# A change to a kernel

A Trainium2 kernel in raw Bass. Each change is traced through the code before it is run; then its result is given, and at the end why.

## The inputs

From the reference program:

~~~python
kernel_name = 'mk_vit_tower_postln_d2_tok_img768_r4_590d81'
~~~

The reference program's inputs, by name, type and shape:

~~~text
x: float32 [32, 96, 96, 3]
L0_tok_W_proj: float32 [768, 192]
L0_tok_b_proj: float32 [192]
L0_tok_cls_token: float32 [1, 1, 192]
L0_tok_pos_embedding: float32 [37, 192]
L0_attn_U_Q: float32 [96, 192]
L0_attn_V_Q: float32 [192, 96]
L0_attn_U_K: float32 [96, 192]
L0_attn_V_K: float32 [192, 96]
L0_attn_U_V: float32 [96, 192]
L0_attn_V_V: float32 [192, 96]
L0_attn_bias_q: float32 [192]
L0_attn_bias_k: float32 [192]
L0_attn_bias_v: float32 [192]
L0_attn_M_U: float32 [16, 64]
L0_attn_M_V: float32 [64, 16]
L0_ffn_slots: float32 [64, 192]
L0_ffn_scale: float32 [64]
L0_ffn_fc1_weight: float32 [64, 192, 768]
L0_ffn_fc1_bias: float32 [64, 768]
L0_ffn_fc2_weight: float32 [64, 768, 192]
L0_ffn_fc2_bias: float32 [64, 192]
L0_ffn_norm_weight: float32 [192]
L1_attn_Wq: float32 [192, 384]
L1_attn_Wk: float32 [192, 384]
L1_attn_Wv: float32 [192, 192]
L1_attn_lambda_p: float32 [12, 1, 1]
L1_attn_Wo: float32 [192, 192]
L1_attn_bo: float32 [192]
L1_ffn_P: float32 [8, 192, 16]
L1_ffn_C: float32 [8, 64, 16]
L1_ffn_W1: float32 [8, 64, 16, 32]
L1_ffn_b1: float32 [8, 64, 32]
L1_ffn_W2: float32 [8, 64, 32, 16]
L1_ffn_b2: float32 [8, 64, 16]
L1_ffn_G1: float32 [128, 64]
L1_ffn_g1b: float32 [64]
L1_ffn_G2: float32 [64, 192]
L1_ffn_g2b: float32 [192]
~~~

## The kernel

This version passes the check below. Parts that the changes do not touch are left out, as marked.

~~~python
from contextlib import ExitStack
import concourse.bass as bass
from concourse import mybir
B, T, D = 32, 37, 192
NPATCH = T - 1
PD = 768
PC = PD // 128
NH, HD = 12, 16
HH = NH // 2
FH = D // 2
R0 = 96
RM = 64
SLOTS = 64
# ... lines 14 to 17 left out
QB = 2 * QP
# ... lines 19 to 24 left out
SEG, SR, SM, SH, SK, SG = 8, 16, 64, 32, 4, 64
CH = SM * SH // 128
TC = 396
TP = 3 * TC
TT = 10
TZ = TT * 128
PARTS = 3
ZR = 6 * SR + PARTS
EPS = 1e-5
TINY = 1e-10
LOW = -3.0e38
WORK = 12310
def tower(nc, io):
# ... lines 38 to 41 left out
    AX = mybir.AxisListType.X
    ds = bass.ds
    def spread(ap, axis, n):
        ap = ap.unsqueeze(axis)
        shape = list(ap.shape)
        shape[axis] = n
        return ap.to_broadcast(shape)
    def nth(step, per, n):
        return step * per + n
    def settle(eng, s, value):
        eng.wait_ge(s, value)
        eng.sem_inc(s_settled, 1)
    with ExitStack() as ctx:
        def sb(name, shape, dt=f32):
            return ctx.enter_context(nc.sbuf_tensor(name, shape, dt))
        def sem(name):
            return ctx.enter_context(nc.semaphore(name))
# ... lines 59 to 62 left out
        KH, ZW = 2 * QB * HH * T, SEG * TP // 2
        W1_WORDS = SEG * SM * SH // 2
        W1_AT = PARTS * 4 * TZ // 2 + ZW + 2 * 128 + 2 * SG + D
        early = sb("early", [128, PC * QB * T + PC * D + KH + 2 * SLOTS * B])
        stream = sb("stream", [128, W1_AT + W1_WORDS])
        def tenant(home, rows, at, shape, dt=f32):
            n = 1
            for x in shape:
                n *= x
            words = n // (2 if dt == bf16 else 1)
            ap = home[0:rows, at:at + words]
            if dt != f32:
                ap = ap.bitcast(dt)
            names = "abcde"[:len(shape)]
            kw = {c: x for c, x in zip(names, shape)}
            return ap.rearrange(f"p ({' '.join(names)}) -> p {' '.join(names)}", **kw)
        class Tenants:
            def __init__(self, home, at=0):
                self.home, self.at = home, at
            def __call__(self, shape, dt=f32):
                ap = tenant(self.home, shape[0], self.at, shape[1:], dt)
                n = 1
                for x in shape[1:]:
                    n *= x
                self.at += n // (2 if dt == bf16 else 1)
                assert self.at <= self.home.shape[1], (self.at, self.home.shape)
                return ap
# ... lines 90 to 100 left out
        w1s = tenant(stream, ZR, W1_AT, [SEG, SM * SH], bf16)
# ... lines 102 to 106 left out
        gate_parts = tenant(stream, 128, 0, [PARTS, 4, TZ], bf16)
        zs = tenant(stream, ZR, PARTS * 4 * TZ // 2, [SEG, TP], bf16)
        ws = tenant(early, PARTS * 32, 0, [2 * SEG, TP], bf16)
        ident = sb("ident", [128, 128])
        hmask = sb("hmask", [FH, HH])
        bmask = sb("bmask", [FH, FH])
        rowc = sb("rowc", [128, 6, D])
# ... lines 114 to 135 left out
        b2s = w([128, PARTS, 4, 128], bf16)
        gate_sel = w([PARTS * 32, SM // 8, 128], bf16)
# ... lines 138 to 145 left out
        out1_b = sb("out1_b", [SG, 1])
# ... lines 147 to 149 left out
        work = sb("work", [128, WORK])
        w = Tenants(work)
# ... lines 152 to 166 left out
        shared = w.at
# ... lines 168 to 170 left out
        sq = attn2
# ... lines 172 to 177 left out
        xn_pair = tenant(work, 128, shared + 2 * QB * H_STRIDE + 2 * QT, [QP, 130])
        r = Tenants(stream, 2 * (TALL + SHORT + FC2 + HID))
# ... lines 180 to 185 left out
        cw = sb("cw", [128, QP, 2 * SLOTS])
        w = Tenants(work, shared)
        tall_ring = w([128, 2, GS * B])
        short_ring = w([128, 2, GS * B])
        hidden = w([128, 2, 2, HID // 2])
        hidden_t = w([128, 2, HC, 128])
        y_out = w([128, 2, D])
# ... lines 193 to 221 stand in the diff
        s_prep_pe = sem("s_prep_products")
        s_prep_dve = sem("s_prep_taken")
        s_prep_pool = sem("s_prep_powers")
        s_patches = sem("s_patches_loaded")
        s_wpatch = sem("s_patch_weights_loaded")
# ... lines 227 to 236 left out
        ATTENTION = ("q_made k_made v_made q_ready k_ready_a k_ready_v v_ready scores row_max shifted probs "
# ... lines 238 to 260 left out
        SMALL_LOADS = [
            (ident, "ident"), (hmask, "hmask"), (bmask, "bmask"), (rowc, "rowc"), (lam, "lam"),
            (v_q_t, "v_q_t"), (u_q_t, "u_q_t"), (v_k_t, "v_k_t"), (u_k, "u_k"), (v_v_t, "v_v_t"), (u_v, "u_v"),
            (m_u, "m_u"), (m_v, "m_v"), (bias_qk, "bias_qk"), (slots, "slots"), (slot_scale, "slot_scale"),
            (slot_sel, "slot_sel"), (out1_b, "out1_b")]
        SMALL = 16 * len(SMALL_LOADS)
        def pe_turn(pe, L, it, src, ready, per, past=0):
            for j in range(QP):
                pe.wait_ge(ready, nth(it, per, past * per + j + 1))
                for kc in range(2):
                    at = ((j % 2) * 2 + kc) * 128
                    mm = pe.transpose(P[0:FH, 4 + j // 2, at:at + ROWS],
                                      src[0:ROWS, j, kc * FH:(kc + 1) * FH], ident[0:ROWS, 0:ROWS])
                if j % 2:
                    mm.then_inc(L["h_turned"], 1)
        def take_turned(eng, copy, L, it, g, dst):
            eng.wait_ge(L["h_turned"], nth(it, 2, g + 1))
            src = P[0:FH, 4 + g, :].rearrange("p (j k e r) -> p j k e r", j=2, k=2, e=2)
            for j in range(2):
                copy(dst[:, :, 4 * g + 2 * j:4 * g + 2 * j + 2, 0:T], src[:, j, :, :, 0:T]).then_inc(L["h_t"], 1)
# ... lines 281 to 332 left out
        def pe_mix(pe, L, it, maps, u):
# ... lines 334 to 339 left out
            for e in range(2):
                for hp in range(HH):
                    w2 = 2 * (HD + 1)
# ... lines 343 to 346 left out
        def pe_attention(pe, L, it, maps, k_heads, after_first=None, before_turn=None, beside_mix=None):
# ... lines 348 to 361 left out
        def act_q(act, L, it, maps, which, bias, k_heads):
            for m in which:
                for mc in range(2):
                    act.wait_ge(L["q_made"], nth(it, 2 * maps, 2 * m + mc + 1))
                    act.activation(q_t[:, m, mc, :], P[0:FH, 4 * m + mc, 0:QT], ACT.Identity,
                                   bias=0.0 if bias is None else bias[:, mc:mc + 1]).then_inc(L["q_ready"], 1)
# ... lines 368 to 415 left out
        def act_attention(act, L, it, maps, after_first=None):
# ... lines 417 to 424 left out
        def dve_norm(dve, L, it, maps, u):
# ... lines 426 to 430 left out
            step = nth(it, QP * (2 if maps == 1 else 5), j * (2 if maps == 1 else 5) + 2 * m)
# ... lines 432 to 442 left out
            if m:
                dve.wait_ge(L["normed"], nth(it, U, u + 1))
                dve.tensor_tensor(attn[0:ROWS, j, :], attn[0:ROWS, j, :], attn2[0:ROWS, j % 2, :],
                                  ALU.subtract).then_inc(L["mapped"], 1)
        def dve_attention(dve, L, it, maps, between=None):
# ... lines 448 to 455 left out
        def pe_turn_rows(pe, it, src, ready, turned, bank):
            for j in range(QP):
                pe.wait_ge(ready, nth(it, QP, j + 1))
                for kc in range(2):
                    at = ((j % 2) * 2 + kc) * ROWS
# ... lines 461 to 479 left out
        def ln_scale(dve, L, it, src, dst):
            dve.wait_ge(L["rstd"], nth(it, 1, 1))
            for j in range(QP):
                dve.tensor_scalar(dst[0:ROWS, j, :], src[0:ROWS, j, :], mv[0:ROWS, j, 0:1], rstd[0:ROWS, j:j + 1],
                                  ALU.subtract, ALU.mult).then_inc(L["h_out"], 1)
        def pool_rstd(pool, L, it):
            settle(pool, L["mv"], nth(it, QP, QP))
            pool.tensor_scalar(var_e[0:ROWS, :], mv[0:ROWS, :, 1], EPS, None, ALU.add).then_inc(L["var"], 1)
# ... lines 488 to 490 left out
        w = Tenants(stream, PARTS * 4 * TZ // 2 + ZW)
        z_proj = w([FH, 2, 128])
        out1_w = w([128, 2, SG])
        out2_w = w([SG, D])
        w = Tenants(early, SEG * TP)
        score_w = w([128, SEG * SM])
        w = Tenants(work, moe_end)
# ... lines 498 to 500 left out
        out_t = tenant(combine_all[:, :, :].rearrange("p a b -> p (a b)"), SG, 0, [TP])
        y_dram = dram("y_dram", [SLOTS, B, D], f32)
        w1_dram = dram("w1_dram", [PARTS, 128, SM * SH], bf16)
        b1_dram = dram("b1_dram", [PARTS, 128, 128], bf16)
        z_dram = dram("z_dram", [PARTS, 128, TP], bf16)
# ... lines 506 to 537 left out
        s_z = sem("s_z_made")
        s_zc = sem("s_z_taken")
        s_zp = sem("s_z_split_steps")
        s_zd = sem("s_z_parts_stored")
# ... lines 542 to 548 stand in the diff
        s_t4 = sem("s_top4")
        s_rp = sem("s_top_marked")
        s_gs = sem("s_gate_steps")
        s_gate = sem("s_gates")
        s_sh = sem("s_scores_shifted")
        s_ge = sem("s_gate_exps")
        s_gt = sem("s_gates_turned")
        s_g0 = sem("s_gate_first_part")
        s_g1 = sem("s_gate_second_part")
        s_g2 = sem("s_gate_third_part")
        s_gl = sem("s_gate_rest")
        s_ws = sem("s_gate_parts_stacked")
        s_u1 = sem("s_unit_hidden")
        s_bc = sem("s_unit_gate_spread")
        s_ua = sem("s_unit_active")
        s_ug = sem("s_unit_gated")
        s_u2 = sem("s_unit_summed")
        s_ac = sem("s_segments_taken")
        s_o1 = sem("s_out1_made")
        s_ot = sem("s_out1_active")
# ... lines 569 to 583 left out
        def moe_sync(sp):
# ... lines 585 to 588 left out
            def gather(groups, at, to):
                for u in range(2):
                    sp.wait_ge(s_yd[u], 16 + 16 * (groups // 2))
                for e in range(2):
                    sp.dma_start(y2[64 * e + at:64 * e + to, :, :],
                                 y_dram.rearrange("s (p e) d -> e s p d", e=2)[e, at:to]).then_inc(s_y2, 16)
# ... lines 595 to 614 left out
            for k, part in enumerate((0, 0, 0, 1, 1, 2)):
                sp.dma_start(w1s[SR * k:SR * (k + 1), :, :], w1v[part]).then_inc(s_w1s, 16)
            b1v = b1_dram.rearrange("n (o s a) c -> n o s (a c)", o=1, s=SEG)
            for part in range(PARTS):
                sp.dma_start(w1s[6 * SR + part:6 * SR + part + 1, :, :], b1v[part]).then_inc(s_w1s, 16)
# ... lines 620 to 692 left out
        def split_pool(pool):
            def parts(rows, cols, out, base):
                src, left = split_in[0:rows, 0:cols], split_left[0:rows, 0:cols]
                pool.tensor_copy(out[:, 0, :], src).then_inc(s_split, 1)
                pool.wait_ge(s_split, base + 1)
                pool.tensor_tensor(left, src, out[:, 0, :], ALU.subtract).then_inc(s_split, 1)
                pool.wait_ge(s_split, base + 2)
                pool.tensor_copy(out[:, 1, :], left).then_inc(s_split, 1)
                pool.wait_ge(s_split, base + 3)
                pool.tensor_tensor(out[:, 2, :], left, out[:, 1, :], ALU.subtract).then_inc(s_split, 1)
                pool.wait_ge(s_split, base + 4)
# ... lines 704 to 746 left out
            def step(it, first, last):
                if not first:
                    pe.wait_ge(LO["resid"], nth(it, QP, 0))
                pe_qk(pe, L1, it, (1,), w_q1, w_k1)
                pe_v(pe, L1, it, 2, w_v1)
                def x3_taken():
                    pe.wait_ge(LO["h_t"], nth(it, QP, QP))
                pe_attention(pe, L1, it, 2, k_heads1, None if first else lambda: turn_x3(it - 1), x3_taken,
                             None if last else lambda j: combine(it + 1, j))
                if not last:
                    pe_turn(pe, L1, it + 1, h_in, L0["h_out"], QP, QUADS)
                pe_turn_rows(pe, it, attn, L1["mapped"], s_at, 6)
                if not last:
                    pe_qk(pe, L1, it + 1, (0,), w_q1, w_k1)
                for j in range(QP):
                    pe.wait_ge(s_att, nth(it, 2, j // 2 + 1))
                    for kc in range(2):
                        mm = pe.matmul(P[0:ROWS, 4 + j // 2, (j % 2) * D:(j % 2 + 1) * D], tok_t[:, j, kc, :], w_o1[:, kc, :],
                                       start=(kc == 0), stop=(kc == 1), skip_group_check=True)
                    if j % 2:
                        mm.then_inc(s_wo, 1)
# ... lines 768 to 828 left out
            def step(it, first, last):
                act_q(act, L1, it, 2, (1,), None, k_heads1)
                act_attention(act, L1, it, 2, None if first else lambda: take_x3(act, act.copy, it - 1, 0))
                if not last:
                    take_turned(act, act.copy, L1, it + 1, 0, h_t)
                take_rows(act, it, s_at, s_att, 6)
                if not last:
                    act_q(act, L1, it + 1, 2, (0,), None, k_heads1)
# ... lines 837 to 844 left out
            def step(it, first, last):
                if not last:
                    pool.wait_ge(s_mix, nth(it, QP, QP))
                    stage(it + 1)
                    pool_rstd(pool, L0, it + (QUADS + 1))
                pool_rstd(pool, LO, it)
                pool.wait_ge(LO["h_out"], nth(it, QP, QP))
                pool.tensor_tensor(h3_all[0:ROWS, ds(it * QP, QP), :], h_out[0:ROWS, :, :],
                                   spread(rowc[0:ROWS, 5, :], 1, QP), ALU.add).then_inc(s_h3, 1)
# ... lines 854 to 1082 left out
            def shares(q):
                lg = P[0:ROWS, 7, 0:QP * SLOTS].rearrange("p (j s) -> p j s", j=QP)
                lt = P[:, 7, QP * SLOTS:QP * SLOTS + QP * T].rearrange("p (j t) -> p j t", j=QP)
                dve.wait_ge(s_lg, q + 1)
                dve.wait_ge(s_lt, q + 1)
                dve.tensor_reduce(rmx[0:ROWS, 0, :], lg, AX, ALU.max).then_inc(s_cd, 1)
                dve.tensor_reduce(rmx[:, 3, :], lt, AX, ALU.max).then_inc(s_cd, 1)
                dve.wait_ge(s_cd, 11 * q + 1)
                dve.tensor_tensor(cw2[0:ROWS, :, :], lg, spread(rmx[0:ROWS, 0, :], 2, SLOTS), ALU.subtract).then_inc(s_cd, 1)
                dve.wait_ge(s_cd, 11 * q + 2)
                dve.tensor_tensor(dw2[:, :, :], lt, spread(rmx[:, 3, :], 2, T), ALU.subtract).then_inc(s_cd, 1)
# ... lines 1094 to 1181 left out
        def l0_act(act):
# ... lines 1183 to 1195 left out
            def exps(q):
                act.wait_ge(s_cd, 11 * q + 3)
                act.activation(ce[0:ROWS, :, :], cw2[0:ROWS, :, :], ACT.Exp).then_inc(s_ce, 1)
                act.wait_ge(s_cd, 11 * q + 4)
                act.activation(de[:, :, :], dw2[:, :, :], ACT.Exp).then_inc(s_ce, 1)
# ... lines 1201 to 1204 left out
            def slot_rows(q):
# ... lines 1206 to 1209 left out
                take_y(act.copy, q, 1)
            front(0)
            for q in range(QUADS):
# ... lines 1213 to 1219 left out
                if q:
                    exps(q - 1)
# ... lines 1222 to 1230 left out
            exps(QUADS - 1)
            combine_rows(QUADS - 1)
            slot_rows(QUADS - 1)
        def l0_pool(pool):
            for q in range(QUADS):
                settle(pool, L0["mv"], QP * q + QP)
                var = mv[0:ROWS, :, 1]
                pool.tensor_scalar(norms[0:ROWS, 0, :], var, EPS, None, ALU.add).then_inc(s_ms, 1)
                pool.tensor_scalar(norms[0:ROWS, 1, :], var, 1.0 + EPS, EPS * EPS, ALU.mult, ALU.add).then_inc(L0["var"], 1)
                pool.wait_ge(s_ms, 4 * q + 1)
                pool.wait_ge(L0["var"], q + 1)
                pool.tensor_tensor(norms[0:ROWS, 2:4, :], norms[0:ROWS, 0:2, :], spread(negh[0:ROWS, :], 1, 2),
                                   ALU.pow).then_inc(L0["rstd"], 1)
                pool.wait_ge(L0["rstd"], q + 1)
                pool.tensor_tensor(small[0:ROWS, 1, :], norms[0:ROWS, 3, :], norms[0:ROWS, 3, :], ALU.mult).then_inc(s_ms, 1)
                settle(pool, s_n2, QP * q + QP)
                pool.wait_ge(s_ms, 4 * q + 2)
                pool.tensor_tensor(small[0:ROWS, 2, :], small[0:ROWS, 0, :], small[0:ROWS, 1, :], ALU.mult).then_inc(s_ms, 1)
# ... lines 1249 to 1252 left out
                for j in range(QP):
                    pool.tensor_scalar(h1_all[0:ROWS, q * QP + j, :], attn[0:ROWS, j, :], mv[0:ROWS, j, 0:1],
                                       norms[0:ROWS, 2, j:j + 1], ALU.subtract, ALU.mult).then_inc(L0["h_out"], 1)
                settle(pool, s_xn, QP * q + QP)
                if q:
                    settle(pool, s_y, 2 * q)
                pool.tensor_copy(xn_pair[0:ROWS, :, 1:129].rearrange("p j (r a) -> p j r a", a=2)[:, :, :, 0],
                                 xn_q[q % 2][0:ROWS, :, 128:D]).then_inc(s_xp, 1)
        def l0_sync(sp):
            sp.dma_start(w_patch[:, :, :], io["w_patch"]).then_inc(s_wpatch, 16)
# ... lines 1263 to 1270 stand in the diff
                sp.dma_start(dst[:], io[name]).then_inc(s_small, 16)
            moe_sync_first(sp)
            for q in range(1, QUADS):
                sp.wait_ge(s_emb, 2 * q)
# ... lines 1275 to 1285 stand in the diff
            sp.dma_start(w2[:, :, :, :], io["w2"]).then_inc(s_w2, 16)
            sp.wait_ge(s_zp, SPLIT)
            sp.dma_start(z_dram.rearrange("n p t -> p n t"), z_parts[:, :, :]).then_inc(s_zd, 16)
            sp.wait_ge(s_zd, 16)
            zv = z_dram.rearrange("n (s r) t -> n r s t", r=SR)
            for k, part in enumerate((0, 1, 2, 0, 1, 0)):
                sp.dma_start(zs[SR * k:SR * (k + 1), :, :], zv[part]).then_inc(s_zs, 16)
            for n in range(3):
                if n:
                    sp.wait_ge(s_ws, n * STACKED)
                tiles = -(-(n + 1) * TC // 128)
                sp.wait_ge(s_g1, tiles)
                sp.wait_ge(s_g2, tiles)
                for part in range(PARTS):
                    for q in range(4):
# ... lines 1301 to 1310 stand in the diff
            for n, (at, cols) in enumerate(CHUNKS):
                for kc in range(2):
                    mm = pe.matmul(P[:, n, 0:cols], z_proj[:, kc, :],
# ... lines 1314 to 1445 stand in the diff
            dve.wait_ge(s_zp, 1)
            dve.tensor_tensor(z_left[:, :], z[:, 0:TP], z_parts[:, 0, :], ALU.subtract).then_inc(s_zp, 1)
            dve.wait_ge(s_zp, 2)
# ... lines 1449 to 1512 stand in the diff
                    for e in range(2):
                        b = q * QB + 2 * j + e
                        mm = pe.matmul(P[64 * e:64 * e + T, 2 + 2 * (q % 2) + j // 2, (j % 2) * D:(j % 2 + 1) * D],
                                       out_t[:, b * T:(b + 1) * T], out2_w[:, :], start=True, stop=True,
                                       skip_group_check=True)
                    if j % 2:
                        mm.then_inc(s_o2, 1)
        def last_dve(dve):
            def residual(q):
                if q >= 2:
                    dve.wait_ge(LO["h_out"], QP * (QUADS + q - 1))
                for g in range(2):
                    dve.wait_ge(s_o2, 2 * q + g + 1)
                    dve.tensor_tensor(summed[q % 2][0:ROWS, 2 * g:2 * g + 2, :],
                                      P[0:ROWS, 2 + 2 * (q % 2) + g, 0:2 * D].rearrange("p (j d) -> p j d", j=2),
                                      h3_all[0:ROWS, q * QP + 2 * g:q * QP + 2 * g + 2, :], ALU.add).then_inc(LO["resid"], 2)
# ... lines 1529 to 1681 left out
~~~

## The check

Each version is built for the chip and then run in the instruction-level simulator with its race detector on. The run must end, and the outputs must be finite and agree with the reference within bounds. A version can fail by a data race, a semaphore race, a deadlock, NaN or inf, wrong values, a read of memory that it has not written, or a refusal by the build. The simulator fills memory that was never written with NaN and refuses most reads of bytes that still belong to an earlier tile. The race detector takes semaphore waits and drains, with what follows from them, as order. Queue order serves between TensorE's matmuls and transposes, except in the row-tile case below; on another engine it does not order a compute instruction's write after an earlier compute instruction's read, whatever the distance. It also counts as data races, when nothing orders them, two engines on one PSUM bank and 32-partition quadrant, reads included; two matmuls from different row tiles of one tiling mode into one bank and quadrant; and two Pool instructions in which different Q7 cores both read or both write the same 16 partitions, the cores being counted from each operand's start partition. A wait on an engine's compute instruction covers its earlier compute instructions. Most reads of SBUF or PSUM bytes last written under another tensor's name are refused, padding included.

## Change 1, to the kernel above

~~~diff
--- before.py
+++ after.py
@@ -193,29 +193,39 @@
         moe_end = w.at
         w = Tenants(work)
         w2 = w([128, CH, SEG, 32])
+        unit_at = w.at
         act_out = w([128, 4, TC])
-        gated = tenant(work, 128, w.at, [8, TC])
-        w.at += 4 * TC
+        gated = w([128, 8, TC])
+        unit_end = w.at
         z = w([128, TZ])
-        z_left = w([128, TP])
+        mlp_out = w([128, 2, TC])
+        left_a = w([128, SEG * SM])
+        gate_t = w([128, SEG * SM])
+        top8_a = w([128, SEG, 8])
+        top4_a = w([128, SEG, 8])
+        top_e_a = w([128, SEG, SK])
+        gate_sum_a = w([128, 2, SEG])
+        w = Tenants(work, unit_at)
         z_parts = w([128, PARTS, TP], bf16)
-        mlp_out = w([128, 2, TC])
-        w = Tenants(work, CH * SEG * 32)
-        scored = w([128, 2, 2, SEG, SM + SK])
-        z_tile = w([128, 2, 128])
-        top8 = w([128, 2, SEG, 8])
-        top4 = w([128, 2, SEG, 8])
-        top_e = w([128, 2, SEG, SK])
-        gate_sum = w([128, 2, 2, SEG])
-        assert w.at <= CH * SEG * 32 + 8 * TC
+        z_left = tenant(work, 128, w.at, [TP])
+        scored_b = w([128, 2, SEG, SM + SK])
+        gate_e_b = w([128, SEG * SM])
+        gate_b = w([128, SEG * SM])
+        left_b = w([128, SEG * SM])
+        top8_b = w([128, SEG, 8])
+        top4_b = w([128, SEG, 8])
+        top_e_b = w([128, SEG, SK])
+        gate_sum_b = w([128, 2, SEG])
+        assert w.at <= unit_end
+        scored = [tenant(rowc[:, :, :].rearrange("p a d -> p (a d)"), 128, 0, [2, SEG, SM + SK]), scored_b]
+        gate_e = [tenant(cw[:, :, :].rearrange("p j s -> p (j s)"), 128, 0, [SEG * SM]), gate_e_b]
+        gate = [tenant(early, 128, SEG * TP + SEG * SM, [SEG * SM]), gate_b]
+        gate_left, top8, top4 = [left_a, left_b], [top8_a, top8_b], [top4_a, top4_b]
+        top_e, gate_sum = [top_e_a, top_e_b], [gate_sum_a, gate_sum_b]
         w = Tenants(early)
         y2 = w([128, PAIRS, D])
         x3_t = w([FH, 2, B, T])
         comb_r = w([128, QP, ROWS])
-        w = Tenants(work, CH * SEG * 32 + 8 * TC + TZ)
-        gate_e = w([128, 2, SEG * SM])
-        gate = w([128, 2, SEG * SM])
-        gate_left = w([128, 2, SEG * SM])
         P = ctx.enter_context(nc.psum_tensor("P", [128, 8, 512], f32))
         s_small = sem("s_small_loaded")
         s_psum0 = sem("s_psum_cleared")
@@ -542,7 +552,8 @@
         s_zs = sem("s_z_parts_stacked")
         s_set = sem("s_mlp_ones_set")
         s_zb = sem("s_mlp_padding_set")
-        s_zt = sem("s_z_tile")
+        s_gq = sem("s_gates_taken")
+        s_gn = sem("s_gate_exps_scaled")
         s_sc = sem("s_scores_made")
         s_sr = sem("s_scores_taken")
         s_mx = sem("s_top8")
@@ -1263,8 +1274,6 @@
             sp.dma_start(patches[:, :, :, :], io["patches"][0]).then_inc(s_patches, 16)
             sp.sem_inc(s_yt, 2)
             sp.sem_inc(LO["h_t"], QP)
-            sp.sem_inc(s_ot, 1)
-            sp.sem_inc(s_ac, 2)
             for u in range(2):
                 sp.sem_inc(s_yd[u], 16)
             for dst, name in SMALL_LOADS:
@@ -1275,11 +1284,22 @@
                 sp.dma_start(patches[:, :, :, :], io["patches"][q]).then_inc(s_patches, 16)
         CHUNKS = [(n * TC, min(TC, TOK - n * TC)) for n in range(3)]
         SPLIT = 4
-        UNITS = [(sq, hh, c, j) for sq in range(2) for hh in range(2) for c in range(CH // 2) for j in range(4)]
-        NU = len(UNITS)
+        UNITS = [(c, sq, hh, i, j) for c in range(3) for sq in range(2) for hh in range(2) for i in range(CH // 2)
+                 for j in range(4)]
+        NU = len(UNITS) // 3
         AHEAD = 2
         STACKED = 16 * 4 * PARTS
+        FIRST = 4
         PRODUCTS = [(0, 0), (0, 1), (1, 0), (0, 2), (1, 1), (2, 0)]
+        BEGINS = {4: 4, 5: 34, 6: 64, 7: NU + 4, 8: NU + 34, 9: NU + 64}
+        def beside(n, at):
+            for t, begin in BEGINS.items():
+                if n == begin + at:
+                    return t
+        def kit(t):
+            return t % 2 if t < FIRST else 0
+        def earlier(t):
+            return max(t - 1, 0) if t < FIRST else t
         def mlp_sync(sp):
             sp.wait_ge(LO["h_t"], QP + QP * QUADS)
             sp.wait_ge(s_h3, QUADS)
@@ -1301,10 +1321,8 @@
                         dst = ws[32 * part:32 * (part + 1), :, n * TC:(n + 1) * TC]
                         sp.dma_start(dst.rearrange("p (s q) t -> p q s t", q=4)[:, q],
                                      gate_parts[32 * q:32 * (q + 1), part, :, n * TC:(n + 1) * TC]).then_inc(s_ws, 16)
-        def tile_pairs(eng, step):
-            with eng.Fori(0, TT // 2 - 1) as it:
-                step(it, False)
-            step(TT // 2 - 1, True)
+        def columns(t):
+            return slice(t * 128, (t + 1) * 128)
         def mlp_pe(pe):
             pe.wait_ge(LO["h_t"], QP + QP * QUADS)
             pe.wait_ge(s_late2, 16 * 4)
@@ -1314,132 +1332,176 @@
                                    x3_t[:, kc, :, :].rearrange("p b t -> p (b t)")[:, at:at + cols],
                                    start=(kc == 0), stop=(kc == 1))
                 mm.then_inc(s_z, 1)
-            def scores(pair):
-                for u in range(2):
-                    pe.wait_ge(s_zt, nth(pair, 2, u + 1))
-                    pe.matmul(P[:, 4 + u, :], z_tile[:, u, :], score_w[:, :], start=True, stop=True).then_inc(s_sc, 1)
-            def step(it, last):
-                if not last:
-                    pe.wait_ge(s_sr, nth(it, 2, 2))
-                    scores(it + 1)
-                for u in range(2):
-                    pe.wait_ge(s_gate, nth(it, 2, u + 1))
-                    for sg in range(4):
-                        mm = pe.transpose(P[:, 6 + u, sg * 128:(sg + 1) * 128], gate[:, u, sg * 128:(sg + 1) * 128],
-                                          ident[:, :])
-                    mm.then_inc(s_gt, 1)
-            scores(0)
-            tile_pairs(pe, step)
+            def scores(t):
+                if t < FIRST:
+                    pe.wait_ge(s_zc, min(3, -(-(t + 1) * 128 // TC)))
+                    if t >= 2:
+                        pe.wait_ge(s_sr, t - 1)
+                elif t > FIRST:
+                    pe.wait_ge(s_gq, t - FIRST)
+                if t == TT - 1:
+                    pe.wait_ge(s_zb, 1)
+                pe.matmul(P[:, 4 + t % 2 if t < FIRST else 5, :], z[:, columns(t)], score_w[:, :],
+                          start=True, stop=True).then_inc(s_sc, 1)
+            def turn_gates(t):
+                if 2 <= t < FIRST:
+                    pe.wait_ge(s_gl, t - 1)
+                pe.wait_ge(s_gate, t + 1)
+                for sg in range(4):
+                    mm = pe.transpose(P[:, 6 + t % 2 if t < FIRST else 5, sg * 128:(sg + 1) * 128],
+                                      gate[kit(t)][:, sg * 128:(sg + 1) * 128], ident[:, :])
+                mm.then_inc(s_gt, 1)
+            def hidden_rows(n):
+                c, sq, hh, i, j = UNITS[n]
+                seg = 4 * sq + j
+                if n >= 3:
+                    pe.wait_ge(s_ua, n - 2)
+                pe.matmul(P[:, n % 3, 0:TC], w1s[:, seg, (hh * (CH // 2) + i) * 128:(hh * (CH // 2) + i + 1) * 128],
+                          zs[:, seg, c * TC:(c + 1) * TC], start=True, stop=True).then_inc(s_u1, 1)
+            def gate_rows(n):
+                c, sq, hh, i, j = UNITS[n]
+                if n % NU == 0:
+                    pe.wait_ge(s_ws, (c + 1) * STACKED)
+                if n >= 2:
+                    pe.wait_ge(s_ug, n - 1)
+                pe.matmul(P[:, 3 + n % 2, 0:TC], gate_sel[:, i, :], ws[:, 2 * (4 * sq + j) + hh, c * TC:(c + 1) * TC],
+                          start=True, stop=True).then_inc(s_bc, 1)
+            def last_bias(c, sq):
+                if c:
+                    pe.wait_ge(s_ac, 2 * c - 1 + sq)
+                    if sq:
+                        pe.wait_ge(s_ot, c)
+                for sg in (2 * sq, 2 * sq + 1):
+                    for k, (g, b) in enumerate(PRODUCTS):
+                        pe.matmul(P[:, 6 + sq, 0:TC], b2s[:, b, sg, :], gate_parts[:, g, sg, c * TC:(c + 1) * TC],
+                                  start=(sg == 2 * sq and k == 0), stop=False, skip_group_check=True)
+            def expert_out(n):
+                c, sq, hh, i, j = UNITS[n]
+                seg = 4 * sq + j
+                pe.wait_ge(s_ug, n + 1)
+                pe.matmul(P[32 * j:32 * j + 32, 6 + sq, 0:TC], w2[:, hh * (CH // 2) + i, seg, :], gated[:, n % 8, :],
+                          start=False, stop=(hh == 1 and i == CH // 2 - 1), skip_group_check=True).then_inc(s_u2, 1)
+            def out_hidden(c):
+                pe.wait_ge(s_ac, 2 * c + 2)
+                for sq in range(2):
+                    mm = pe.matmul(P[0:SG, 7, 0:TC], out1_w[:, sq, :], mlp_out[:, sq, :], start=(sq == 0), stop=(sq == 1))
+                mm.then_inc(s_o1, 1)
+            for t in range(FIRST):
+                scores(t)
+            for t in range(FIRST):
+                turn_gates(t)
             pe.wait_ge(s_zs, 16 * 6)
             pe.wait_ge(s_w1s, 16 * 9)
             pe.wait_ge(s_set, 1)
             pe.wait_ge(s_split, 26)
             pe.wait_ge(s_w2, 16)
-            with pe.Fori(0, 3) as it:
-                pe.wait_ge(s_ws, nth(it, STACKED, STACKED))
-                def hidden_rows(n):
-                    sq, hh, c, j = UNITS[n]
-                    seg, i = 4 * sq + j, hh * (CH // 2) + c
-                    if n == 0:
-                        pe.wait_ge(s_ot, nth(it, 1, 1))
-                    if n >= 3:
-                        pe.wait_ge(s_ua, nth(it, NU, n - 2))
-                    pe.matmul(P[:, n % 3, 0:TC], w1s[:, seg, i * 128:(i + 1) * 128], zs[:, seg, ds(it * TC, TC)],
-                              start=True, stop=True).then_inc(s_u1, 1)
-                def gate_rows(n):
-                    sq, hh, c, j = UNITS[n]
-                    seg = 4 * sq + j
-                    if n >= 3:
-                        pe.wait_ge(s_ug, nth(it, NU, n - 2))
-                    pe.matmul(P[:, 3 + n % 3, 0:TC], gate_sel[:, c, :], ws[:, 2 * seg + hh, ds(it * TC, TC)],
-                              start=True, stop=True).then_inc(s_bc, 1)
-                def last_bias(sq):
-                    pe.wait_ge(s_ac, nth(it, 2, sq + 1))
-                    for sg in (2 * sq, 2 * sq + 1):
-                        for k, (g, b) in enumerate(PRODUCTS):
-                            pe.matmul(P[:, 6 + sq, 0:TC], b2s[:, b, sg, :], gate_parts[:, g, sg, ds(it * TC, TC)],
-                                      start=(sg == 2 * sq and k == 0), stop=False, skip_group_check=True)
-                def expert_out(n):
-                    sq, hh, c, j = UNITS[n]
-                    seg, i = 4 * sq + j, hh * (CH // 2) + c
-                    pe.wait_ge(s_ug, nth(it, NU, n + 1))
-                    pe.matmul(P[32 * j:32 * j + 32, 6 + sq, 0:TC], w2[:, i, seg, :], gated[:, n % 8, :],
-                              start=False, stop=(hh == 1 and c == CH // 2 - 1), skip_group_check=True).then_inc(s_u2, 1)
-                for k in range(AHEAD):
-                    hidden_rows(k)
-                for n in range(0, NU + 4, 4):
-                    for k in range(n, min(n + 4, NU)):
-                        if k + AHEAD < NU:
-                            hidden_rows(k + AHEAD)
-                        gate_rows(k)
-                    if n in (0, NU // 2):
-                        last_bias(n // (NU // 2))
-                    if n >= 4:
-                        for k in range(n - 4, n):
-                            expert_out(k)
-                pe.wait_ge(s_ac, nth(it, 2, 4))
-                for sq in range(2):
-                    mm = pe.matmul(P[0:SG, 0, 0:TC], out1_w[:, sq, :], mlp_out[:, sq, :], start=(sq == 0), stop=(sq == 1))
-                mm.then_inc(s_o1, 1)
+            for k in range(AHEAD):
+                hidden_rows(k)
+            for n in range(0, 3 * NU + 4, 4):
+                for k in range(n, min(n + 4, 3 * NU)):
+                    if k + AHEAD < 3 * NU:
+                        hidden_rows(k + AHEAD)
+                    gate_rows(k)
+                    t = beside(k, 0)
+                    if t:
+                        scores(t)
+                    t = beside(k, 26)
+                    if t:
+                        turn_gates(t)
+                if n >= 4:
+                    c, sq, hh, i, j = UNITS[n - 4]
+                    if (hh, i) == (0, 0):
+                        last_bias(c, sq)
+                    for k in range(n - 4, n):
+                        expert_out(k)
+                if n > NU and n % NU == 12:
+                    out_hidden(n // NU - 1)
+            out_hidden(2)
         def mlp_act(act):
             act.wait_ge(LO["h_out"], QP * QUADS)
             for n, (at, cols) in enumerate(CHUNKS):
                 act.wait_ge(s_z, n + 1)
                 act.copy(z[:, at:at + cols], P[:, n, 0:cols]).then_inc(s_zc, 1)
-            act.wait_ge(s_zc, 3)
             act.wait_ge(s_h3, QUADS)
-            def stage_tiles(pair):
-                for u in range(2):
-                    act.copy(z_tile[:, u, :], z[:, ds(pair * 256 + u * 128, 128)]).then_inc(s_zt, 1)
-            def take_scores(pair):
-                for u in range(2):
-                    act.wait_ge(s_sc, nth(pair, 2, u + 1))
-                    act.copy(scored[:, u, 0, :, 0:SM], P[:, 4 + u, :].rearrange("p (s m) -> p s m", m=SM)).then_inc(s_sr, 1)
-            def step(it, last):
-                if not last:
-                    stage_tiles(it + 1)
-                for u in range(2):
-                    act.wait_ge(s_t4, nth(it, 4, 2 * u + 2))
-                    act.activation(top_e[:, u, :, :], top_e[:, u, :, :], ACT.Exp).then_inc(s_ge, 1)
-                    act.wait_ge(s_sh, nth(it, 2, u + 1))
-                    act.activation(gate_e[:, u, :], gate_e[:, u, :], ACT.Exp).then_inc(s_ge, 1)
-                if not last:
-                    act.wait_ge(s_rp, nth(it, 2, 2))
-                    take_scores(it + 1)
-                for u in range(2):
-                    act.wait_ge(s_gt, nth(it, 2, u + 1))
-                    act.copy(gate_parts[:, 0, :, ds(it * 256 + u * 128, 128)],
-                             P[:, 6 + u, :].rearrange("p (s t) -> p s t", s=4)).then_inc(s_g0, 1)
-                for u in range(2):
-                    act.wait_ge(s_gl, nth(it, 2, u + 1))
-                    act.copy(gate_parts[:, 1, :, ds(it * 256 + u * 128, 128)],
-                             gate_left[:, u, :].rearrange("p (s t) -> p s t", s=4)).then_inc(s_g1, 1)
-            stage_tiles(0)
+            def take_scores(t):
+                act.wait_ge(s_sc, t + 1)
+                if t >= 2:
+                    act.wait_ge(s_rp, earlier(t))
+                    act.wait_ge(s_sh, earlier(t))
+                elif t == 1:
+                    act.wait_ge(s_zp, SPLIT)
+                act.copy(scored[kit(t)][:, 0, :, 0:SM],
+                         P[:, 4 + t % 2 if t < FIRST else 5, :].rearrange("p (s m) -> p s m", m=SM)).then_inc(s_sr, 1)
+            def exps(t):
+                u = kit(t)
+                act.wait_ge(s_t4, 2 * t + 2)
+                act.activation(top_e[u][:, :, :], top_e[u][:, :, :], ACT.Exp).then_inc(s_ge, 1)
+                act.wait_ge(s_sh, t + 1)
+                act.activation(gate_e[u][:, :], gate_e[u][:, :], ACT.Exp).then_inc(s_ge, 1)
+            def first_part(t):
+                act.wait_ge(s_gt, t + 1)
+                act.copy(gate_parts[:, 0, :, columns(t)],
+                         P[:, 6 + t % 2, :].rearrange("p (s t) -> p s t", s=4)).then_inc(s_g0, 1)
+            def second_part(t):
+                act.wait_ge(s_gl, t + 1)
+                act.copy(gate_parts[:, 1, :, columns(t)],
+                         gate_left[kit(t)][:, :].rearrange("p (s t) -> p s t", s=4)).then_inc(s_g1, 1)
+            def take_gates(t):
+                act.wait_ge(s_gt, t + 1)
+                act.wait_ge(s_g2, t)
+                act.copy(gate_t[:, :], P[:, 5, :]).then_inc(s_gq, 1)
+            def take_sum(c, sq):
+                act.wait_ge(s_u2, c * NU + (sq + 1) * (NU // 2))
+                act.copy(mlp_out[:, sq, :], P[:, 6 + sq, 0:TC]).then_inc(s_ac, 1)
+            def out_rows(c):
+                act.wait_ge(s_o1, c + 1)
+                act.activation(out_t[:, c * TC:(c + 1) * TC], P[0:SG, 7, 0:TC], ACT.Gelu_apprx_tanh,
+                               bias=out1_b[:, 0:1]).then_inc(s_ot, 1)
             take_scores(0)
-            tile_pairs(act, step)
-            act.wait_ge(s_g2, TT)
-            with act.Fori(0, 3) as it:
-                for n in range(NU):
-                    act.wait_ge(s_u1, nth(it, NU, n + 1))
-                    if n >= 4:
-                        act.wait_ge(s_ug, nth(it, NU, n - 3))
-                    act.activation(act_out[:, n % 4, :], P[:, n % 3, 0:TC], ACT.Gelu_apprx_tanh).then_inc(s_ua, 1)
-                    if n == NU // 2 + 7:
-                        act.wait_ge(s_u2, nth(it, NU, NU // 2))
-                        act.copy(mlp_out[:, 0, :], P[:, 6, 0:TC]).then_inc(s_ac, 1)
-                act.wait_ge(s_u2, nth(it, NU, NU))
-                act.copy(mlp_out[:, 1, :], P[:, 7, 0:TC]).then_inc(s_ac, 1)
-                act.wait_ge(s_o1, nth(it, 1, 1))
-                act.activation(out_t[:, ds(it * TC, TC)], P[0:SG, 0, 0:TC], ACT.Gelu_apprx_tanh,
-                               bias=out1_b[:, 0:1]).then_inc(s_ot, 1)
+            take_scores(1)
+            exps(0)
+            exps(1)
+            take_scores(2)
+            first_part(0)
+            take_scores(3)
+            second_part(0)
+            first_part(1)
+            exps(2)
+            second_part(1)
+            exps(3)
+            for t in (2, 3):
+                first_part(t)
+                second_part(t)
+            act.wait_ge(s_g2, FIRST)
+            for n in range(3 * NU):
+                act.wait_ge(s_u1, n + 1)
+                if n >= 4:
+                    act.wait_ge(s_ug, n - 3)
+                act.activation(act_out[:, n % 4, :], P[:, n % 3, 0:TC], ACT.Gelu_apprx_tanh).then_inc(s_ua, 1)
+                if n % NU == NU // 2 + 7:
+                    take_sum(n // NU, 0)
+                if n > NU and n % NU == 7:
+                    take_sum(n // NU - 1, 1)
+                if n > NU and n % NU == 15:
+                    out_rows(n // NU - 1)
+                t = beside(n, 3)
+                if t:
+                    take_scores(t)
+                t = beside(n, 16)
+                if t:
+                    exps(t)
+                t = beside(n, 28)
+                if t:
+                    take_gates(t)
+            take_sum(2, 1)
+            out_rows(2)
         def mlp_dve(dve):
             dve.wait_ge(LO["h_out"], QP * QUADS)
             dve.memset(z[:, TOK:TZ], 0.0).then_inc(s_zb, 1)
             dve.wait_ge(LO["h_t"], QP + QP * QUADS)
             dve.wait_ge(s_h3, QUADS)
-            for u in range(2):
-                dve.memset(scored[:, u, 0, :, SM:SM + SK], LOW).then_inc(s_zb, 1)
-                dve.memset(top4[:, u, :, SK:2 * SK], LOW).then_inc(s_zb, 1)
+            dve.memset(scored[0][:, 0, :, SM:SM + SK], LOW).then_inc(s_zb, 1)
+            dve.memset(top4[0][:, :, SK:2 * SK], LOW).then_inc(s_zb, 1)
             dve.wait_ge(s_zb, 1)
             dve.wait_ge(s_zc, 3)
             dve.tensor_copy(z_parts[:, 0, :], z[:, 0:TP]).then_inc(s_zp, 1)
@@ -1449,64 +1511,144 @@
             dve.tensor_copy(z_parts[:, 1, :], z_left[:, :]).then_inc(s_zp, 1)
             dve.wait_ge(s_zp, 3)
             dve.tensor_tensor(z_parts[:, 2, :], z_left[:, :], z_parts[:, 1, :], ALU.subtract).then_inc(s_zp, 1)
+            dve.wait_ge(s_zp, SPLIT)
+            dve.memset(scored[1][:, 0, :, SM:SM + SK], LOW).then_inc(s_zb, 1)
+            dve.memset(top4[1][:, :, SK:2 * SK], LOW).then_inc(s_zb, 1)
             dve.wait_ge(s_zb, 5)
-            with dve.Fori(0, TT // 2) as it:
-                for u in range(2):
-                    settle(dve, s_sr, nth(it, 2, u + 1))
-                    for s in range(SEG):
-                        mx = dve.max(top8[:, u, s, :], scored[:, u, 0, s, 0:SM])
+            def largest(t, a, b):
+                u = kit(t)
+                if a == 0:
+                    dve.wait_ge(s_sr, t + 1)
+                    if t >= 2:
+                        dve.wait_ge(s_sh, earlier(t))
+                for s in range(a, b):
+                    mx = dve.max(top8[u][:, s, :], scored[u][:, 0, s, 0:SM])
+                if b == SEG:
                     mx.then_inc(s_mx, 1)
-                    dve.wait_ge(s_mx, nth(it, 2, u + 1))
-                    dve.tensor_copy(top4[:, u, :, 0:SK], top8[:, u, :, 0:SK]).then_inc(s_t4, 1)
-                    dve.tensor_tensor(top_e[:, u, :, :], top8[:, u, :, 0:SK], top8[:, u, :, 0:1].to_broadcast([128, SEG, SK]),
-                                      ALU.subtract).then_inc(s_t4, 1)
-                    settle(dve, s_t4, nth(it, 4, 2 * u + 1))
-                    for s in range(SEG):
-                        rp = dve.match_replace(scored[:, u, 1, s, :], top4[:, u, s, :], scored[:, u, 0, s, :], LOW)
+            def four(t):
+                u = kit(t)
+                dve.wait_ge(s_mx, t + 1)
+                dve.tensor_copy(top4[u][:, :, 0:SK], top8[u][:, :, 0:SK]).then_inc(s_t4, 1)
+                dve.tensor_tensor(top_e[u][:, :, :], top8[u][:, :, 0:SK], top8[u][:, :, 0:1].to_broadcast([128, SEG, SK]),
+                                  ALU.subtract).then_inc(s_t4, 1)
+            def mark(t, a, b):
+                u = kit(t)
+                if a == 0:
+                    dve.wait_ge(s_t4, 2 * t + 1)
+                for s in range(a, b):
+                    rp = dve.match_replace(scored[u][:, 1, s, :], top4[u][:, s, :], scored[u][:, 0, s, :], LOW)
+                if b == SEG:
                     rp.then_inc(s_rp, 1)
-                for u in range(2):
-                    dve.wait_ge(s_ge, nth(it, 4, 2 * u + 1))
-                    dve.tensor_reduce(gate_sum[:, u, 0, :], top_e[:, u, :, :], AX, ALU.add).then_inc(s_gs, 1)
-                    dve.wait_ge(s_gs, nth(it, 6, 3 * u + 1))
-                    dve.reciprocal(gate_sum[:, u, 1, :], gate_sum[:, u, 0, :]).then_inc(s_gs, 1)
-                    dve.wait_ge(s_ge, nth(it, 4, 2 * u + 2))
-                    dve.wait_ge(s_rp, nth(it, 2, u + 1))
-                    g = gate[:, u, :].rearrange("p (s m) -> p s m", m=SM)
-                    dve.scalar_tensor_tensor(g, scored[:, u, 1, :, 0:SM], LOW,
-                                             gate_e[:, u, :].rearrange("p (s m) -> p s m", m=SM),
-                                             ALU.is_equal, ALU.mult).then_inc(s_gs, 1)
-                    dve.wait_ge(s_gs, nth(it, 6, 3 * u + 3))
-                    dve.tensor_tensor(g, g, spread(gate_sum[:, u, 1, :], 2, SM), ALU.mult).then_inc(s_gate, 1)
-                for u in range(2):
-                    dve.wait_ge(s_g0, nth(it, 2, u + 1))
-                    dve.tensor_tensor(gate_left[:, u, :].rearrange("p (s t) -> p s t", s=4),
-                                      P[:, 6 + u, :].rearrange("p (s t) -> p s t", s=4),
-                                      gate_parts[:, 0, :, ds(it * 256 + u * 128, 128)], ALU.subtract).then_inc(s_gl, 1)
-            with dve.Fori(0, 3) as it:
-                for n in range(NU):
-                    dve.wait_ge(s_ua, nth(it, NU, n + 1))
-                    dve.wait_ge(s_bc, nth(it, NU, n + 1))
-                    if n >= 8:
-                        dve.wait_ge(s_u2, nth(it, NU, n - 7))
-                    dve.tensor_tensor(gated[:, n % 8, :], act_out[:, n % 4, :], P[:, 3 + n % 3, 0:TC],
-                                      ALU.mult).then_inc(s_ug, 1)
+            def shares(t):
+                u = kit(t)
+                dve.wait_ge(s_ge, 2 * t + 1)
+                dve.tensor_reduce(gate_sum[u][:, 0, :], top_e[u][:, :, :], AX, ALU.add).then_inc(s_gs, 1)
+                dve.wait_ge(s_gs, 2 * t + 1)
+                dve.reciprocal(gate_sum[u][:, 1, :], gate_sum[u][:, 0, :]).then_inc(s_gs, 1)
+            def select(t):
+                u = kit(t)
+                dve.wait_ge(s_gn, t + 1)
+                dve.wait_ge(s_rp, t + 1)
+                if t >= 2:
+                    dve.wait_ge(s_gt, earlier(t))
+                dve.scalar_tensor_tensor(gate[u][:, :].rearrange("p (s m) -> p s m", m=SM), scored[u][:, 1, :, 0:SM], LOW,
+                                         gate_e[u][:, :].rearrange("p (s m) -> p s m", m=SM),
+                                         ALU.is_equal, ALU.mult).then_inc(s_gate, 1)
+            def rest(t):
+                dve.wait_ge(s_g0, t + 1)
+                if t >= 2:
+                    dve.wait_ge(s_g2, t - 1)
+                dve.tensor_tensor(gate_left[kit(t)][:, :].rearrange("p (s t) -> p s t", s=4),
+                                  P[:, 6 + t % 2, :].rearrange("p (s t) -> p s t", s=4),
+                                  gate_parts[:, 0, :, columns(t)], ALU.subtract).then_inc(s_gl, 1)
+            for t in (0, 2):
+                for u in (t, t + 1):
+                    largest(u, 0, SEG)
+                    four(u)
+                    mark(u, 0, SEG)
+                for u in (t, t + 1):
+                    shares(u)
+                for u in (t, t + 1):
+                    select(u)
+                for u in (t, t + 1):
+                    rest(u)
+            for n in range(3 * NU):
+                dve.wait_ge(s_ua, n + 1)
+                dve.wait_ge(s_bc, n + 1)
+                if n >= 8:
+                    dve.wait_ge(s_u2, n - 7)
+                dve.tensor_tensor(gated[:, n % 8, :], act_out[:, n % 4, :], P[:, 3 + n % 2, 0:TC],
+                                  ALU.mult).then_inc(s_ug, 1)
+                for k in range(4):
+                    t = beside(n, 5 + k)
+                    if t:
+                        largest(t, 2 * k, 2 * k + 2)
+                t = beside(n, 9)
+                if t:
+                    four(t)
+                for k in range(8):
+                    t = beside(n, 11 + k)
+                    if t:
+                        mark(t, k, k + 1)
+                t = beside(n, 20)
+                if t:
+                    shares(t)
+                t = beside(n, 24)
+                if t:
+                    select(t)
         def mlp_pool(pool):
             pool.wait_ge(s_zd, 16)
-            with pool.Fori(0, TT // 2) as it:
-                for u in range(2):
-                    pool.wait_ge(s_mx, nth(it, 2, u + 1))
-                    pool.tensor_tensor(gate_e[:, u, :].rearrange("p (s m) -> p s m", m=SM), scored[:, u, 0, :, 0:SM],
-                                       top8[:, u, :, 0:1].to_broadcast([128, SEG, SM]), ALU.subtract).then_inc(s_sh, 1)
-                for u in range(2):
-                    pool.wait_ge(s_g1, nth(it, 2, u + 1))
-                    at = ds(it * 256 + u * 128, 128)
-                    pool.tensor_tensor(gate_parts[:, 2, :, at], gate_left[:, u, :].rearrange("p (s t) -> p s t", s=4),
-                                       gate_parts[:, 1, :, at], ALU.subtract).then_inc(s_g2, 1)
+            def shifted_scores(t):
+                u = kit(t)
+                pool.wait_ge(s_mx, t + 1)
+                if t >= 2:
+                    pool.wait_ge(s_gate, earlier(t))
+                pool.tensor_tensor(gate_e[u][:, :].rearrange("p (s m) -> p s m", m=SM), scored[u][:, 0, :, 0:SM],
+                                   top8[u][:, :, 0:1].to_broadcast([128, SEG, SM]), ALU.subtract).then_inc(s_sh, 1)
+            def scaled(t):
+                u = kit(t)
+                pool.wait_ge(s_gs, 2 * t + 2)
+                pool.wait_ge(s_ge, 2 * t + 2)
+                pool.tensor_tensor(gate_e[u][:, :].rearrange("p (s m) -> p s m", m=SM),
+                                   gate_e[u][:, :].rearrange("p (s m) -> p s m", m=SM),
+                                   spread(gate_sum[u][:, 1, :], 2, SM), ALU.mult).then_inc(s_gn, 1)
+            def third_part(t):
+                pool.wait_ge(s_g1, t + 1)
+                if t >= FIRST:
+                    pool.wait_ge(s_gl, t + 1)
+                pool.tensor_tensor(gate_parts[:, 2, :, columns(t)], gate_left[kit(t)][:, :].rearrange("p (s t) -> p s t", s=4),
+                                   gate_parts[:, 1, :, columns(t)], ALU.subtract).then_inc(s_g2, 1)
+            def parts(t):
+                g = gate_t[:, :].rearrange("p (s t) -> p s t", s=4)
+                pool.wait_ge(s_gq, t + 1 - FIRST)
+                pool.tensor_copy(gate_parts[:, 0, :, columns(t)], g).then_inc(s_g0, 1)
+                pool.wait_ge(s_g0, t + 1)
+                left = gate_left[kit(t)][:, :].rearrange("p (s t) -> p s t", s=4)
+                pool.tensor_tensor(left, g, gate_parts[:, 0, :, columns(t)], ALU.subtract).then_inc(s_gl, 1)
+                pool.wait_ge(s_gl, t + 1)
+                pool.tensor_copy(gate_parts[:, 1, :, columns(t)], left).then_inc(s_g1, 1)
+                third_part(t)
+            for t in (0, 1):
+                shifted_scores(t)
+            for t in (0, 1):
+                scaled(t)
+            for t in (2, 3):
+                shifted_scores(t)
+            for t in (0, 1):
+                third_part(t)
+            for t in (2, 3):
+                scaled(t)
+            for t in (2, 3):
+                third_part(t)
+            for t in range(FIRST, TT):
+                shifted_scores(t)
+                scaled(t)
+                parts(t)
         summed, normed = (attn, xn), (h_out, h_in)
         def last_pe(pe):
             for q in range(QUADS):
                 if q == 0:
-                    pe.wait_ge(s_ot, 4)
+                    pe.wait_ge(s_ot, 3)
                 if q >= 2:
                     pe.wait_ge(LO["resid"], QP * (QUADS + q - 1))
                 for j in range(QP):
~~~

### Trace

1. Hunks in order.
- Layout: `gated` full size; `z`, `mlp_out` and kit 0 pieces after it; `z_parts`, `z_left` and kit 1 inside the unit area; other kit 0 pieces in `rowc`, `cw`, `early`.
- `s_zt` goes; `s_gq`, `s_gn` are new.
- Pre-increments of `s_ot` and `s_ac` go.
- `UNITS` runs over c; `BEGINS`, `kit`, `earlier` are new.
- PE: scores in banks 4/5, then 5; transposes in 6/7, then 5; gate spread in 3/4; out1 in 7.
- ACT, DVE, Pool are unrolled, with tiles 4 to 9 beside the units.
- `last_pe` waits for `s_ot` 3.

2. Does the layout fit? `w2` takes 4096 words, `act_out` ends at 5680, `gated` at 8848, `z` at 10128, `mlp_out` at 10920, `left_a` at 11432, `gate_t` at 11944, the small ones at 12120, below 12310. Unit area: `z_parts` 4096 to 5878, `z_left` 5878 to 7066, `scored_b` to 6966, three 512s to 8502, small ones to 8678, below 8848. `rowc` has 1152 words for 1088. With QP = 4 (four j at 192 columns over two banks), `cw` has 512 for 512. `early` has 1776+1152+3552+4096 = 10576; `gate[0]` ends at 10528, behind `ws` (9504) and `score_w` (10016). All fit.

3. Are the borrowed homes free? ACT writes `scored[0]` after `act.wait_ge(s_h3, QUADS)`, and DVE's memset has the same wait, so Pool's `rowc` row 5 reads are over. Pool writes `cw` after `s_zd`. Whether the final part reads `rowc` again is in lines left out. `z` now lies at 8848 to 10128 and is written before the `s_h3` wait; who held those words in layer 1 is also left out. The old footprint reached 12306 (`mlp_out`), so no new words enter, but the timing for these stays unseen.

4. `scored_b` overlaps `z_left`. Can ACT overwrite it early? `elif t == 1: act.wait_ge(s_zp, SPLIT)` closes that, and DVE's memsets wait for `s_zp` too. `largest` follows `dve.wait_ge(s_zb, 5)`: z, two, two make 5.

5. First four tiles, circular waits? ACT: scores 0, 1, exps 0, 1, scores 2, first 0, scores 3, second 0, first 1, exps 2. Exps(0) needs `s_t4` 2 and `s_sh` 1. Pool scales 0 at `s_gs` 2, `s_ge` 2. DVE selects at `s_gn` 1. PE scores(3) needs `s_sr` 2, before the turns. First(0) gives `s_g0` 1, rest(0) `s_gl` 1, second(0) `s_g1` 1. DVE reaches largest(2) after rest(1), which needs first(1), placed before exps(2). Pool's third(0), third(1) need second(1), placed before exps(3), while scaled(2) needs only `s_ge` 6. Turn(2) needs `s_gl` 1. The chain ends.

6. Reuse in kits. Tile 2: largest waits `s_sh` 1, covering Pool's read of `top8`. Take_scores(2) waits `s_rp` 1 and `s_sh` 1. Mark(2) overwrites half 1 after select(0) read it on DVE itself; queue order is not enough. Rest(0) waits `s_g0` 1, behind `s_gt` 1 and `s_gate` 1, so it is ordered. For mark(5) after select(4): turn(4) at unit 30 waited for `s_gate` 5, and DVE's `s_bc` waits beyond 31 cover it. Four(5) after mark(4): select(4) waited `s_rp` 5. `gate_sum` is rewritten after select's `s_gn`. `gate_e` is rewritten by Pool after `s_gate`. `gate[0]` waits `s_gt`.

7. `gated` covers kit 1 and the end of `z_parts`, and `act_out` covers the rest of `z_parts`. Can unit 0 clobber them? `act.wait_ge(s_g2, FIRST)` follows Pool's third(3), itself behind second(3), rest(3), first(3), and Pool's `s_zd`. DVE waits `s_ua` before `gated`. Closed.

8. `z` for scores: t=3 asks `s_zc` 2, and column 512 lies in chunk 1. Tile 6 reads 768 to 896, chunk 2, with no direct `s_zc` wait. DVE waited `s_zc` 3 before any gate, and PE waited `s_gate` 4. Tile 9 waits `s_zb` 1 for the padding.

9. Beside tile 4, begin 4. PE scores at 4, ACT takes at 7, DVE largest 9 to 12, four 13, mark 15 to 22, ACT exps 20, shares 24, select 28, turn 30, ACT take_gates 32, next scores 34. At 30 PE has issued hidden up to 32 and experts up to 23; DVE at 28 needs `s_u2` 21, available. At 34 PE waits `s_gq` 1; ACT at 32 needs `s_ug` 29 and `s_u1` 33, both reachable. Tiles 7 to 9 begin at 132, 162, 192 with the same spacing.

10. Pool parts: `gate_t` is rewritten after `act.wait_ge(s_g2, t)`. `left_a` is rewritten by Pool after its own third_part read; `s_gq` stands behind ACT's `s_g2` wait, giving order. `s_g0`, `s_g1` and `s_gl` change incrementing engine at tile 4, but Pool's first comes only after all four old ones through `s_g2` 4, so no wait can be met otherwise.

11. Banks. Bank 4 for gate_rows(1): its reader take_scores(2) precedes `s_gate` 3, which PE waited for. Bank 5: scores(4) follows take_scores(3); turn follows take_scores through `s_gate`; the next scores follows `s_gq`. Spread banks alternate with `s_ug` n-1. Bank 6 at last_bias(0,0): PE has waited for `s_ug`, behind rest(3). Bank 7: take_sum(0,1) at unit 135, `s_ac` 2, out_hidden(0) at 140, out_rows at 143, last_bias(1,1) at 196 waits `s_ac` 2 and `s_ot` 1. The Trainium skill's PSUM page makes first_mm clear the bank's `has_written` bits, not its data, for the quadrants written; the opening bias matmul writes all 128 partitions, and no other group is open in that bank.

12. Chunk data. Chunk 0 needs 4 tiles, chunk 1 ceil(792/128) = 7, chunk 2 ten. Gate_rows(128) waits `s_ws` 2·STACKED; tile 6 is finished near 92 and its DMAs need no unit beyond. Bias(1) comes after that wait. Writes to tiles 4 to 9 and reads of earlier chunks touch different columns.

13. End counts. `s_ac` reaches 6, out_hidden(2) waits 6, `s_ot` ends at 3, matching `last_pe`. `mlp_out[:, 0]` is rewritten after out_rows waited `s_o1`. Values: exp over sum, then the mask, equals the old mask then scaling. Pool operands are all SBUF and share partitions; fp32 to bf16 copies on Pool are legal engine work.

14. No fault follows from the printed lines. The riskiest new access is `gated` over kit 1, closed by `act.wait_ge(s_g2, FIRST)` with `s_ua`. What stays open is the earlier occupant of the new `z` words and later use of `rowc`. A pass is forecast.

Verdict before the run: it passes the check (chance of passing: 77 in 100).

### Result

The version passed the check.

## Why change 1 passed

A near version deadlocked:

~~~text
DeadlockException: Deadlock detected!
simulate(): machine quiescent with 24 timeline(s) still parked — deadlock:
  core 0 I-10741: parked on SemWait { wait: SyncWait { sync_type: semaphore, id: 240, ant_name: Some("s_gate_second_part"), wait_mode: sem_ge_imm, wait_value: Some(2), wait_reg: None }, receive_overhead_ns: 35 }
  core 0 I-262: parked on SemWait { wait: SyncWait { sync_type: semaphore, id: 240, ant_name: Some("s_gate_second_part"), wait_mode: sem_ge_imm, wait_value: Some(4), wait_reg: None }, receive_overhead_ns: 0 }
[cut]
~~~

From that version to this one:

~~~diff
--- before.py
+++ after.py
@@ -1629,11 +1629,16 @@
                 pool.tensor_copy(gate_parts[:, 1, :, columns(t)], left).then_inc(s_g1, 1)
                 third_part(t)
-            for t in (0, 2):
-                for u in (t, t + 1):
-                    shifted_scores(u)
-                for u in (t, t + 1):
-                    scaled(u)
-                for u in (t, t + 1):
-                    third_part(u)
+            for t in (0, 1):
+                shifted_scores(t)
+            for t in (0, 1):
+                scaled(t)
+            for t in (2, 3):
+                shifted_scores(t)
+            for t in (0, 1):
+                third_part(t)
+            for t in (2, 3):
+                scaled(t)
+            for t in (2, 3):
+                third_part(t)
             for t in range(FIRST, TT):
                 shifted_scores(t)
~~~

The easiest place to break is the start, where four tiles interleave on Pool and ACT. ACT issues `exps(2)` before `second_part(1)`. `exps(2)` waits for `s_sh` at 3, which only Pool's `shifted_scores(2)` supplies. Pool's `third_part(1)` waits for `s_g1` at 2, which only `second_part(1)` supplies.

In the near version Pool finished `third_part` for tiles 0 and 1 before `shifted_scores(2)`. That closes the cycle: `third_part(1)`, `second_part(1)`, `exps(2)`, `shifted_scores(2)`, `third_part(1)`. The message fits: I-10741 parked on `s_gate_second_part` at 2 is likely `third_part(1)`. The wait for 4 is likely the sync engine's `sp.wait_ge(s_g1, tiles)`, a consequence, since ceil(396/128) = 4.

Here `for t in (2, 3): shifted_scores(t)` stands before the first `third_part`. Those calls need `s_mx` 3 and 4 and `s_gate` 1 and 2. DVE reaches `largest(2)` after `rest(1)`, which needs `first_part(1)`, and ACT issues that before `exps(2)`. `scaled(2)` follows `third_part(1)` but gates only `select(2)`, which neither `exps(2)` nor `second_part(1)` awaits. The rule comes from the code: each engine takes its waits in program order, so the cross-engine wait graph must have no cycle.

The trace in hindsight. The forecast was right. Step 5 decided the start, but only partly. It noted that Pool's third parts need `second(1)`, yet never set down that `second_part(1)` is queued behind `exps(2)`, whose `s_sh` 3 comes from `shifted_scores(2)`. Both versions share that edge; what separates them is that Pool now issues `shifted_scores(2)` before `third_part(1)`. Step 5 is also loose in two places: `third_part(0)` needs only `second_part(0)` (`s_g1` 1), and `scaled(2)` waits for `s_gs` 6 as well as `s_ge` 6. Neither changes its conclusion.

Step 8 is false in "Tile 6 reads 768 to 896, chunk 2": columns 768 to 791 belong to chunk 1. Its conclusion stands, because `s_zc` 3 covers both.

Step 3 left the earlier occupant of the new `z` words and later use of `rowc` to left-out lines. The pass settles both for the simulator; a chip was not run.

To carry over. When unrolled tiles are interleaved across engines, list each queue's order and, for every wait, ask what stands ahead of its increment on the producing queue, through to the consumer's own later instructions.
